# A change to a kernel

A Trainium2 kernel in raw Bass. Each change is traced through the code before it is run; then its result is given, and at the end why.

## The inputs

The reference program's inputs, by name, type and shape:

~~~text
L0_attn_x: float32 [16, 512, 128]
L0_attn_qkv_w: float32 [384, 128]
L0_attn_qkv_b: float32 [384]
L0_attn_proj_w: float32 [128, 128]
L0_attn_proj_b: float32 [128]
L0_ffn_router_w: float32 [160, 128]
L0_ffn_expert_bias: float32 [160]
L0_ffn_w_gate: float32 [160, 64, 128]
L0_ffn_w_down: float32 [160, 128, 64]
L0_ffn_w_gate_shared: float32 [64, 128]
L0_ffn_w_down_shared: float32 [128, 64]
L0_c: float32 [16, 128]
L0_wmod: float32 [128, 768]
~~~

## The kernel

This version passes the check below. Parts that the changes do not touch are left out, as marked.

~~~python
from contextlib import ExitStack
import concourse.bass as bass
import concourse.mybir as mybir
from concourse.alu_op_type import AluOpType as ALU
F32, BF16, I32, U32 = mybir.dt.float32, mybir.dt.bfloat16, mybir.dt.int32, mybir.dt.uint32
ACT = mybir.ActivationFunctionType
AX = mybir.AxisListType
P = 128
NB, S, D = 16, 512, 128
NT = S // P
H, HD = 16, 8
NE, TOPK, INTER = 160, 8, 64
# ... lines 13 to 15 left out
PCOL = -(-NPAGE // P)
# ... lines 17 to 21 left out
SCALE = 1.0 / HD ** 0.5
NEG = -3.0e38
# ... lines 24 to 26 left out
TAKEN = float(2 ** 18)
TAKERS = NB * S * TOPK
FREE = 4 * GRP * P
class Events:
    def __init__(self, sem, names):
        self.sem, self.names, self.k = sem, names, 0
    def done(self, ins, name):
        assert self.names[self.k % len(self.names)] == name, (name, self.names[self.k % len(self.names)])
        self.k += 1
        ins.then_inc(self.sem, 1)
    def wait(self, eng, name, n):
        wait(eng, self.sem, n * len(self.names) + self.names.index(name) + 1)
def wait(eng, sem, value):
    if not isinstance(value, int) or value > 0:
        eng.wait_ge(sem, value)
    if not isinstance(value, int) and eng.engine == mybir.EngineType.SP:
        apart(eng)
def apart(eng):
    eng.nop(nofuse=True)
def merge(*streams):
    timed = []
    for order, (steps, start, end, *lag) in enumerate(streams):
        share = (end - start) / len(steps)
        for k, step in enumerate(steps):
            for j, (name, f) in enumerate(step.items()):
                at = start + share * (k + 0.5 + j * (lag[0] if lag else 0.9) / max(len(step) - 1, 1))
                timed.append((at, order, k, j, {name: f}))
    return [t[-1] for t in sorted(timed, key=lambda t: t[:4])]
def run(eng_name, eng, steps):
    for step in steps:
        if eng_name in step:
            step[eng_name](eng)
def build(nc, x, wts, bvec, brow, wexp, wds, const, constb, out):
    with ExitStack() as ctx:
        def sb(name, shape, dt=F32):
            return ctx.enter_context(nc.sbuf_tensor(name, shape, dt))
        def sem(name):
            return ctx.enter_context(nc.semaphore(name))
# ... lines 65 to 73 left out
        at = 0
        for name, width in (("wq", D), ("wqr", D), ("wk", D), ("wkr", D), ("wv", D), ("wp", D), ("rw", NE),
                            ("wmod", 6 * D), ("cT", NB), ("wgs", INTER), ("bq", 1), ("bqr", 1), ("bk", 1),
                            ("bkr", 1), ("bp", 1)):
            col[name] = w_all[:, at:at + width]
            at += width
        assert at == nw
        bv_bc = sb("bv_bc", [P, D])
        eb_row = sb("eb_row", [1, NE])
        wds_sb = sb("wds_sb", [INTER, D])
        c_all = sb("c_all", [P, const.shape[1]])
        cosT, sinT = c_all[:, 0:S], c_all[:, S:2 * S]
        ident = c_all[:, 2 * S:2 * S + P]
        iota_e = c_all[:, 2 * S + P:2 * S + P + NE]
# ... lines 88 to 95 stand in the diff
        oneb = sb("oneb", [P, S], BF16)
        mhalf = sb("mhalf", [P, NT])
        silu_c = sb("silu_c", [P, NB])
        sig_c = sb("sig_c", [P, NB])
        mod = sb("mod", [P, 6, NB])
        gsign = sb("gsign", [P, 2, NB])
        gabs = sb("gabs", [P, 2, NB])
        gneg = sb("gneg", [P, 2, NB])
        ga_bp = sb("ga_bp", [P, NB])
        xr = sb("xr", [P, NB * NT, D])
        vh = sb("vh", [P, NB, S])
        qm = sb("qm", [P, 2, 2, S], BF16)
        km = sb("km", [P, 2, 2, S], BF16)
        qe = sb("qe", [P, 2, 2, S], BF16)
        ke = sb("ke", [P, 2, 2, S], BF16)
        prob = sb("prob", [P, 20, S])
        v_ext = sb("v_ext", [P, NT, H, 32])
# ... lines 113 to 121 left out
        rest = sb("rest", [P, S])
        part = {"q": sb("q_part", [P, 3, S], BF16), "k": sb("k_part", [P, 3, S], BF16)}
        rmax = sb("rmax", [P, 2, 8, NT])
# ... lines 125 to 157 left out
        fill = sb("fill", [1, NE])
# ... lines 159 to 166 left out
        bank = [ctx.enter_context(nc.psum_tensor(f"bank{i}", [P, 512], F32)) for i in range(8)]
        MX, ST, PV, MA, MB = bank[0:2], bank[2:5], bank[5], bank[6], bank[7]
        s_const, s_x, s_zero, s_set, s_zfill, s_rest = (
            sem(n) for n in ("s_const", "s_x", "s_zero", "s_set", "s_zfill", "s_rest"))
        s_modd, s_modp, s_moda = sem("s_modd"), sem("s_modp"), sem("s_moda")
        pre_d = Events(sem("pre_d"), ["stats", "aggr", "var", "xn", "q_a", "q_b", "q", "k_a", "k_b", "k", "v"])
        pre_g = Events(sem("pre_g"), ["rstd", "q_rest", "q_3", "k_rest", "k_3"])
        pre_a = Events(sem("pre_a"), ["hT", "q_1", "q_2", "k_1", "k_2"])
        pre_p = Events(sem("pre_p"), ["T", "q_a", "q_b", "k_a", "k_b", "v"])
        s_store = {"q": sem("s_store_q"), "k": sem("s_store_k")}
        s_mxp, s_mxd = sem("s_mxp"), sem("s_mxd")
        fin_d = Events(sem("fin_d"), ["m1", "rest", "m2", "m3"])
# ... lines 179 to 185 stand in the diff
        post_d = Events(sem("post_d"), ["x1", "stats", "aggr", "var", "xn", "v8", "i8", "cut", "chosen",
                                        "w1", "w2", "w3", "w4", "w5", "total", "total_i", "full_i", "newp", "endp",
                                        "curd0", "jump0", "jump", "openrow", "filled", "fill", "curd1", "curd2", "cur", "nextp",
                                        "step0", "zs0", "place0", "pos0", "step1", "zs1", "place1", "pos1",
                                        "pos_s", "base", "ids", "wts", "row_of"])
        post_g = Events(sem("post_g"), ["rstd"])
        s_scat = sem("s_scat")
        s_ends = sem("s_ends")
        s_tab, s_tabd, s_tabp = sem("s_tab"), sem("s_tabd"), sem("s_tabp")
        s_out = sem("s_out")
        SETDONE = 13
        def plain_rows(e, n):
            for d, src in ((qd, zerob), (kd, oneb)):
                e.dma_start(d[bass.ds(n, 1), :, MAXROW:64].rearrange("o a r (g t) -> (r g) (o a) t", t=S),
                            src[:, :].rearrange("p (o t) -> p o t", o=1).broadcast_to([P, 2, S])).then_inc(s_rest, 16)
        setup = [
            {"sp": lambda e: [
# ... lines 203 to 205 left out
                e.dma_start(cb_all[:, :], constb).then_inc(s_const, 16),
# ... lines 207 to 213 left out
            {"pool": lambda e: [
                e.memset(v_ext[:, :, :, :], 0.0).then_inc(s_zero, 1),
                e.wait_ge(s_zero, 1),
                e.memset(v_ext[:, :, :, HD:HD + 1], 1.0).then_inc(s_zero, 1)],
             "dve": lambda e: [
# ... lines 219 to 223 left out
                e.memset(fill[:, :], 0.0).then_inc(s_set, 1),
# ... lines 225 to 232 left out
            {"act": lambda e: [e.wait_ge(s_const, 96),
                               e.activation(sig_c[:, :], col["cT"], ACT.Exp, scale=-1.0).then_inc(s_moda, 1)]},
            {"dve": lambda e: [e.wait_ge(s_moda, 1),
                               e.tensor_scalar(sig_c[:, :], sig_c[:, :], 1.0, None, ALU.add).then_inc(s_modd, 1),
# ... lines 237 to 243 left out
            {"dve": lambda e: [
# ... lines 245 to 247 left out
                e.tensor_scalar(gsign[:, :, :], mod[:, 2::3, :], 0.0, 2.0, ALU.is_ge, ALU.mult).then_inc(s_modd, 1),
# ... lines 249 to 252 left out
                e.scalar_tensor_tensor(out=mod[:, 2::3, :], in0=gsign[:, :, :], scalar=-1.0, in1=gabs[:, :, :],
                                       op0=ALU.add, op1=ALU.mult).then_inc(s_modd, 1),
                e.tensor_scalar(mod[:, 1::3, :], mod[:, 1::3, :], 1.0, None, ALU.add).then_inc(s_modd, 1),
# ... lines 256 to 259 left out
        def xtile(n, t):
            return xr[:, bass.ds(n * NT + t, 1), :].rearrange("p o d -> p (o d)")
        def seq(n):
            return xr[:, bass.ds(n * NT, NT), :]
        def mcol(j, n):
            return mod[:, j, bass.ds(n, 1)]
        def x_loads(first, last):
            return [{"sp": lambda e: e.dma_start(
                xr[:, first * NT:last * NT, :].rearrange("p (n t) d -> p n t d", t=NT),
                x[first:last].rearrange("n (t p) d -> p n t d", p=P)).then_inc(s_x, 16)}]
# ... lines 270 to 276 left out
        def first_clears():
            return [{"sp": lambda e, z=z: [e.wait_ge(s_set, SETDONE), clear(e, z)]} for z in range(Z0)]
        def clears(n):
            return [{"sp": lambda e, z=z: clear(e, n * ZN + (Z0 - ZN + z))} for z in range(ZN)]
        def pre(n):
# ... lines 282 to 318 left out
            def modulate(e):
                pre_p.wait(e, "T", n)
                pre_a.done(e.activation(hT[:, :], MA[:, :], ACT.Identity, bias=mcol(0, n), scale=mcol(1, n)), "hT")
            steps.append({"dve": norm, "pe": tr, "act": modulate})
            stores = []
            for w, prev in (("q", None), ("k", "q")):
                def proj_a(e, w=w, prev=prev):
                    if prev is None:
                        pre_a.wait(e, "hT", n)
                    else:
                        pre_d.wait(e, prev + "_b", n)
                    pre_p.done(e.matmul(MA[:, :], col["w" + w], hT[:, :], start=True, stop=True), w + "_a")
                def rope_a(e, w=w):
# ... lines 332 to 334 left out
                    pre_d.done(e.scalar_tensor_tensor(out=rot_a[:, :], in0=MA[:, :], scalar=col["b" + w], in1=cosT,
                                                      op0=ALU.add, op1=ALU.mult), w + "_a")
# ... lines 337 to 339 left out
                def rope_b(e, w=w):
                    pre_p.wait(e, w + "_b", n)
                    pre_d.done(e.scalar_tensor_tensor(out=rot_b[:, :], in0=MA[:, :], scalar=col["b" + w + "r"],
                                                      in1=sinT, op0=ALU.add, op1=ALU.mult), w + "_b")
                def turned(e, w=w):
                    pre_d.wait(e, w + "_b", n)
                    pre_g.wait(e, "k_rest" if w == "q" else "q_rest", n - 1 if w == "q" else n)
                    pre_d.done(e.tensor_tensor(full[:, :], rot_a[:, :], rot_b[:, :], ALU.add), w)
                def part1(e, w=w):
                    pre_d.wait(e, w, n)
                    wait(e, s_store[w], 16 * 6 * n)
                    pre_a.done(e.activation(part[w][:, 0, :], full[:, :], ACT.Identity), w + "_1")
                def rest1(e, w=w):
                    pre_a.wait(e, w + "_1", n)
                    pre_g.wait(e, "k_3" if w == "q" else "q_3", n - 1 if w == "q" else n)
                    pre_g.done(e.tensor_tensor(rest[:, :], full[:, :], part[w][:, 0, :], ALU.subtract),
                               w + "_rest")
                def part2(e, w=w):
                    pre_g.wait(e, w + "_rest", n)
                    pre_a.done(e.activation(part[w][:, 1, :], rest[:, :], ACT.Identity), w + "_2")
                def part3(e, w=w):
                    pre_a.wait(e, w + "_2", n)
                    pre_g.done(e.tensor_tensor(part[w][:, 2, :], rest[:, :], part[w][:, 1, :], ALU.subtract),
                               w + "_3")
                def store(e, w=w):
                    pre_g.wait(e, w + "_3", n)
                    stacks = (qd if w == "q" else kd)[bass.ds(n, 1)].rearrange("o a r (g t) -> (o a) r g t", t=S)
                    for first, parts in (Q_RUNS if w == "q" else K_RUNS):
                        m = len(parts)
                        for par in range(2):
                            dst = stacks[par, first * 8:(first + m) * 8].rearrange("(s r) g t -> (r g) s t", s=m)
                            src = part[w][par * 64:(par + 1) * 64, parts[0]:parts[0] + (1 if w == "q" else m), :]
                            e.dma_start(dst, src.broadcast_to([64, m, S]) if w == "q" and m > 1 else src) \
# ... lines 373 to 377 left out
                stores.append({"sp": store})
# ... lines 379 to 381 left out
                    last = e.matmul(MA[:, t * P:(t + 1) * P], hT[:, t * P:(t + 1) * P], col["wv"],
                                    start=True, stop=True)
                pre_p.done(last, "v")
            def v_keep(e):
                pre_p.wait(e, "v", n)
                pre_d.done(e.tensor_tensor(
                    vh[:, bass.ds(n, 1), :].rearrange("p o (t d) -> p (o t) d", d=D),
                    MA[:, :].rearrange("p (t d) -> p t d", d=D),
                    bv_bc[:, :].rearrange("p (o d) -> p o d", o=1).broadcast_to([P, NT, D]), ALU.add), "v")
# ... lines 391 to 447 stand in the diff
                fin_d.done(e.scalar_tensor_tensor(out=rmax_rest[:, :], in0=flat, scalar=-1.0,
                                                  in1=rmax_part[:, 0, :], op0=ALU.mult, op1=ALU.subtract), "rest")
                fin_d.wait(e, "rest", n)
                fin_d.done(e.tensor_copy(rmax_part[:, 1, :], rmax_rest[:, :]), "m2")
                fin_d.wait(e, "m2", n)
                fin_d.done(e.tensor_tensor(rmax_part[:, 2, :], rmax_rest[:, :], rmax_part[:, 1, :],
                                           ALU.subtract), "m3")
            mx_b = MX[0][:, :].bitcast(BF16)
            def turn(e):
                fin_d.wait(e, "m3", n)
                apart(e)
                for j in range(3):
                    last = e.transpose(mx_b[0:64, j * P:(j + 1) * P], rmax_part[:, j, :], identb)
                last.then_inc(s_finp, 1)
            def keep(e):
                e.wait_ge(s_finp, n + 1)
                wait(e, s_mstore, 32 * n)
                e.activation(rmax_T[:, :], mx_b[0:64, 0:3 * P], ACT.Identity).then_inc(s_fina, 1)
            def store(e):
                wait(e, s_fina, n + 1)
                for par in range(2):
                    dst = qd[bass.ds(n, 1), par].rearrange("o r t -> (o r) t")[MAXROW:MAXROW + 3, :]
# ... lines 470 to 519 stand in the diff
                def take(e):
                    e.wait_ge(s_pv, 4 * n + c + 1)
                    wait(e, s_ot, 4 * n + c - 1)
                    e.activation(oT[:, c % 2, :], PV[:, :], ACT.Identity).then_inc(s_ov, 1)
                def turn(e):
                    e.wait_ge(s_ov, 4 * n + c + 1)
                    for t in range(NT):
                        last = e.transpose(PV[:, t * P:(t + 1) * P], oT[:, c % 2, t * P:(t + 1) * P], ident)
                    last.then_inc(s_ot, 1)
                def norm(e):
                    heads = PV[:, :].rearrange("p (t g d) -> p t g d", t=NT, g=4)
                    e.wait_ge(s_ot, 4 * n + c + 1)
                    wait(e, s_on, 4 * n + c)
                    e.reciprocal(rden[:, :, :], heads[:, :, :, HD]).then_inc(s_rd, 1)
                    e.wait_ge(s_rd, 4 * n + c + 1)
                    if c == 0:
                        post_p.wait(e, "onT", n - 1)
                    e.tensor_tensor(onorm[:, :, 32 * c:32 * c + 32].rearrange("p t (g d) -> p t g d", g=4),
# ... lines 538 to 577 stand in the diff
                post_a.wait(e, "h2", n)
                wait(e, s_zfill, 16 * (Z0 + ZN * n))
                apart(e)
            e.indirect_dma_start(
                out=pages, in_=h2[:, t, :], in_offset=None,
                out_offset=bass.IndirectOffsetOnAxis(ap=pos_s[:, t * TOPK + k:t * TOPK + k + 1], axis=0),
            ).then_inc(s_scat, 16)
        def post(n):
            steps = []
# ... lines 587 to 593 left out
            def on_keep(e):
                P_.wait(e, "onT", n)
                D_.wait(e, "pos1", n - 1)
                A_.done(e.activation(onT, MB[:, :], ACT.Identity), "onT")
# ... lines 598 to 601 left out
            def gate(e):
                P_.wait(e, "proj", n)
                A_.done(e.activation(att, MB[:, :], ACT.Identity, bias=ga_bp[:, bass.ds(n, 1)],
                                     scale=mcol(2, n)), "att")
# ... lines 606 to 611 left out
            def residual(e):
                P_.wait(e, "attT", n)
                D_.done(e.tensor_tensor(seq(n), seq(n), MB[:, :].rearrange("p (t d) -> p t d", d=D), ALU.add), "x1")
            def measure(e):
                D_.wait(e, "x1", n)
                apart(e)
# ... lines 618 to 621 left out
                apart(e)
# ... lines 623 to 626 left out
                D_.done(e.tensor_scalar(var2[:, :], mv2[:, :, 1], EPS, None, ALU.add), "var")
# ... lines 628 to 637 left out
            def turn(e):
# ... lines 639 to 642 left out
            def modulate(e):
                P_.wait(e, "h2T", n)
                A_.done(e.activation(h2T[:, :], MB[:, :], ACT.Identity, bias=mcol(3, n), scale=mcol(4, n)), "h2T")
                wait(e, s_vx, 4 * (n + 1))
                A_.done(e.activation(vh[:, bass.ds(n, 1), :].rearrange("p o t -> p (o t)"), MB[:, :],
                                     ACT.Identity, bias=mcol(3, n), scale=mcol(4, n)), "h2T_keep")
            steps.append({"dve": norm, "pe": turn, "act": modulate})
# ... lines 650 to 720 left out
                ("fill", lambda e: e.scalar_tensor_tensor(out=fill[:, :], in0=newp[:, :], scalar=-float(P),
                                                          in1=total[:, :], op0=ALU.mult, op1=ALU.add)),
# ... lines 723 to 728 left out
            def page_op(e, k):
# ... lines 730 to 732 left out
                elif name not in ("openrow", "filled"):
# ... lines 734 to 743 left out
            def spread_keep(e):
                P_.wait(e, "bc", n)
                D_.wait(e, "place1", n - 1)
                A_.done(e.activation(page_bc[:, :, :].rearrange("p a k -> p (a k)"), MB[:, 0:2 * NE],
                                     ACT.Identity), "bc")
            def ends_store(e):
                D_.wait(e, "endp", n)
                e.dma_start(ends_d[:, bass.ds(n * NE, NE)], endp[:, :]).then_inc(s_ends, 16)
            for k in range(0, len(paging), 3):
                steps.append({"dve": lambda e, k=k: [page_op(e, kk) for kk in range(k, min(k + 3, len(paging)))]})
            steps.append({"pe": spread, "act": spread_keep, "sp": ends_store})
            for half in range(2):
                def rank(e, half=half):
# ... lines 757 to 760 left out
                    for k in range(2):
                        dst = MB[:, k * NE:(k + 1) * NE]
                        e.matmul(dst, onesb[0:1, :], filled[:, :], start=True, stop=False)
                        for t in range(2 * half + k):
                            e.matmul(dst, onesb, chosen[:, t, :], start=False, stop=False)
                        last = e.matmul(dst, upper, chosen[:, 2 * half + k, :], start=False, stop=True)
                    P_.done(last, f"z{half}")
                def where(e, half=half):
                    z = MB[:, 0:2 * NE].rearrange("p (t k) -> p t k", k=NE)
                    wide = [page_bc[:, a:a + 1, :].broadcast_to([P, 2, NE]) for a in range(2)]
                    P_.wait(e, f"z{half}", n)
                    A_.wait(e, "bc", n)
                    D_.done(e.scalar_tensor_tensor(out=step_p[:, :, :], in0=z, scalar=TAKEN, in1=wide[0],
                                                   op0=ALU.is_ge, op1=ALU.mult), f"step{half}")
                    if half == 1:
                        D_.wait(e, "pos0", n)
                    D_.done(e.tensor_tensor(place[:, :, :], z, wide[1], ALU.add), f"zs{half}")
                    D_.wait(e, f"zs{half}", n)
                    D_.done(e.tensor_tensor(place[:, :, :], place[:, :, :], step_p[:, :, :], ALU.add), f"place{half}")
                def pick(e, half=half):
                    D_.wait(e, f"place{half}", n)
                    apart(e)
# ... lines 783 to 785 left out
                steps.append({"pe": rank, "dve": where})
                steps.append({"dve": pick})
# ... lines 788 to 792 left out
            def back_keep(e):
                P_.wait(e, "h2", n)
                wait(e, s_scat, 16 * NT * TOPK * n)
                A_.done(e.activation(h2[:, :, 0:D], MB[:, :].rearrange("p (t d) -> p t d", d=D), ACT.Identity), "h2")
            steps.append({"pe": back, "act": back_keep})
            def keep(e):
                D_.wait(e, "pos1", n)
                wait(e, s_scat, 16 * NT * TOPK * n)
                D_.done(e.tensor_scalar(pos_s[:, :], pos8[:, :, :].rearrange("p t k -> p (t k)"), -TAKEN, None, ALU.add), "pos_s")
                D_.done(e.tensor_copy(h2[:, :, BASE], row_of[:, :]), "base")
                D_.done(e.tensor_scalar(h2[:, :, IDS:WTS], i8[:, :, :], float(P), None, ALU.mult), "ids")
                D_.done(e.scalar_tensor_tensor(
                    out=h2[:, :, WTS:ROW], in0=sg[:, :, :], scalar=2.5,
                    in1=sg_sum[:, :].rearrange("p (t o) -> p t o", o=1).broadcast_to([P, NT, TOPK]),
                    op0=ALU.mult, op1=ALU.mult), "wts")
                D_.wait(e, "base", n)
                D_.done(e.tensor_scalar(row_of[:, :], row_of[:, :], float(S * TOPK), None, ALU.add), "row_of")
            steps.append({"dve": keep})
            return steps
        def scatters(n):
# ... lines 813 to 826 stand in the diff
                    streams.append((x_loads(2, 4) if i == -1 else x_loads(4, 9) + x_loads(9, NB), 0.1, 0.6))
            else:
                streams.append((clears(i), 0.3, 0.7))
            if pre_ and not (isinstance(i, int) and i == -2):
                streams.append(([{"sp": lambda e: plain_rows(e, i + 2)}], 0.05, 0.05))
            if pre_:
                streams.append((pre(i + 2), 0.0, 0.85))
                streams.append((max_loads(i + 2, (0, 1)), 0.93, 0.96))
            if post_:
                streams.append((post(i - 1), 0.0, 0.97))
            if scat_:
                streams.append((scatters(i - 2), 0.0, 0.8))
            return merge(*streams)
        small = sb("small", [P, 4, PCOL])
        tab = qm[0:1, :, :, :].rearrange("p a h t -> p (a h t)").bitcast(I32)[:, 0:PCOL * P]
        page_expert = km[:, :, :, :].rearrange("p a h t -> p (a h t)").bitcast(F32)[:, 0:NPAGE]
        table_i = sb("table_i", [P, PCOL], I32)
        arena = prob[:, :, :].rearrange("p a b -> p (a b)")
# ... lines 845 to 851 left out
        y_sb = v_ext[:, :, :, :].rearrange("p t h d -> p (t h d)").rearrange("p (g j d) -> p g j d", g=4, j=GRP)
# ... lines 853 to 857 left out
        s_xl = [sem(f"s_xl{g}") for g in range(4)]
        s_ys = [sem(f"s_ys{g}") for g in range(4)]
        s_T, s_XT, s_G, s_H, s_Y, s_YD, s_YA = (sem(n) for n in ("s_T", "s_XT", "s_G", "s_H", "s_Y", "s_YD", "s_YA"))
        own_d = Events(sem("own_d"), ["hit", "hit_k", "hit_w", "rank", "set", "w", "place", "row"])
        LAST = NB - 1
        table = [
            {"sp": lambda e: [
                e.wait_ge(s_ends, 16 * NB),
                wait(e, s_pv, 4 * NB),
                e.dma_start(ends_bc, ends_d[0, :].partition_broadcast(P)).then_inc(s_tab, 16)]},
            {"dve": lambda e: [
                e.wait_ge(s_tab, 16),
                post_d.wait(e, "row_of", LAST),
                [e.tensor_scalar(ends_junk[:, c, :], ends_bc, page_no[:, c:c + 1], 0.0, ALU.is_le, ALU.add,
                                 accum_out=small[:, 0, c:c + 1]) for c in range(PCOL)],
                [e.tensor_scalar(junk[:, c, 0:NB], ends_bc.rearrange("p (n k) -> p n k", k=NE)[:, :, NE - 1],
                                 page_no[:, c:c + 1], 0.0, ALU.is_le, ALU.add,
                                 accum_out=small[:, 1, c:c + 1]) for c in range(PCOL)][-1].then_inc(s_tabd, 1),
                e.wait_ge(s_tabd, 1),
                e.scalar_tensor_tensor(out=small[:, 2, :], in0=small[:, 1, :], scalar=-float(NE), in1=small[:, 0, :],
                                       op0=ALU.mult, op1=ALU.add).then_inc(s_tabd, 1),
# ... lines 879 to 884 left out
                e.tensor_tensor(small[:, 0, :], small[:, 0, :], small[:, 2, :], ALU.add).then_inc(s_tabd, 1),
# ... lines 886 to 888 left out
            {"sp": lambda e: [
# ... lines 890 to 904 left out
        def b_rows(G):
            return pages[bass.ds(G * GRP * P, GRP * P), :].rearrange("(j p) d -> p j d", p=P)
        def b_load(k):
            def f(e):
                _, wrow = nc.values_load_multi_w_load_instructions(
                    tab[0:1, bass.ds(k * 4 * GRP, 4 * GRP)], engines=[mybir.EngineType.SP],
                    min_val=0, max_val=(NE - 1) * P,
                    skip_runtime_bounds_check_because="every entry is a count, at least 0, and cut at the last expert")
                for g in range(4):
# ... lines 914 to 917 left out
                    for j in range(GRP):
                        e.dma_start(w_in[:, g, j, :], wexp[bass.ds(wrow[g * GRP + j], P), :]).then_inc(s_xl[g], 16)
# ... lines 920 to 934 left out
        def b_steps(k, which):
            steps = []
            for g in which:
                G = b_group(k, g)
                first = isinstance(k, int) and k == 0
# ... lines 940 to 1008 left out
                step = {}
# ... lines 1010 to 1030 left out
        s_gbd, s_gbp, s_gba = (sem(n) for n in ("s_gbd", "s_gbp", "s_gba"))
        s_sum, s_tot, s_gated, s_fin, s_shp, s_sha = (
            sem(n) for n in ("s_sum", "s_tot", "s_gated", "s_fin", "s_shp", "s_sha"))
        s_y8 = [sem("s_y8_0"), sem("s_y8_1")]
        s_o = [sem("s_o0"), sem("s_o1")]
        ones_sq = sb("ones_sq", [P, P])
        diag4 = xn2[:, :, :]
        def gates():
            steps = [{"dve": lambda e: [e.memset(ones_sq[:, :], 1.0).then_inc(s_gbd, 1)]}]
            for q in range(4):
# ... lines 1041 to 1053 left out
                def take(e, q=q):
                    e.wait_ge(s_gbp, q + 1)
                    e.activation(gb_bc[:, 4 * q:4 * q + 4, :].rearrange("p a d -> p (a d)"), bank[7][:, :],
                                 ACT.Identity).then_inc(s_gba, 1)
# ... lines 1058 to 1082 left out
        def sums(n, b, k):
            def total_(e):
                e.wait_ge(s_y8[b], 16 * (k + 1))
                wait(e, s_gated, n - 1)
                e.tensor_reduce(total_y[b].rearrange("p (t d) -> p t d", d=D),
                                y8[b].rearrange("p (t k d) -> p t d k", t=NT, k=TOPK), AX.X, ALU.add).then_inc(s_sum, 1)
                e.wait_ge(s_sum, n + 1)
                e.wait_ge(s_shp, 2 * n + 2)
                e.tensor_tensor(total_y[b], total_y[b], bank[2 * b + 1][:, :], ALU.add).then_inc(s_tot, 1)
            def gate(e):
                wait(e, s_tot, n + 1)
                wait(e, s_o[b], 16 * k)
                e.tensor_tensor(o_sb[b].rearrange("p (t d) -> p t d", d=D), total_y[b].rearrange("p (t d) -> p t d", d=D),
                                gb_bc[:, bass.ds(n, 1), :].broadcast_to([P, NT, D]), ALU.mult).then_inc(s_gated, 1)
                wait(e, s_gated, n + 1)
                e.tensor_tensor(o_sb[b].rearrange("p (t d) -> p t d", d=D), o_sb[b].rearrange("p (t d) -> p t d", d=D),
                                seq(n), ALU.add).then_inc(s_fin, 1)
# ... lines 1100 to 1104 left out
        def stage_c(e, name):
# ... lines 1106 to 1111 left out
            def pair(k, more=True):
                for b in range(2):
                    n = 2 * k + b
                    sum_, put = sums(n, b, k)
                    run(name, e, [shared(n, b), sum_] + ([y8_load(n + 2, b, k + 1)] if more else []) + [put])
            pair(0)
            with e.Fori(1, NB // 2 - 1) as k:
                pair(k)
            pair(NB // 2 - 1, more=False)
            if name == "sp":
                for b in range(2):
                    e.wait_ge(s_o[b], 16 * NB // 2)
        def program(name):
            def f(e):
                run(name, e, setup)
                run(name, e, turn_a(-2, ex_=False, mx_=False, post_=False, scat_=False))
                run(name, e, turn_a(-1, ex_=False, post_=False, scat_=False))
# ... lines 1129 to 1133 left out
                run(name, e, turn_a(NB - 1, pre_=False, mx_=False))
# ... lines 1135 to 1137 left out
                if name == "sp":
# ... lines 1139 to 1160 left out
        block.sync(program("sp"))
# ... lines 1162 to 1165 left out
def kernel(L0_attn_x, L0_attn_qkv_w, L0_attn_qkv_b, L0_attn_proj_w, L0_attn_proj_b, L0_ffn_router_w,
           L0_ffn_expert_bias, L0_ffn_w_gate, L0_ffn_w_down, L0_ffn_w_gate_shared, L0_ffn_w_down_shared,
           L0_c, L0_wmod):
    import ml_dtypes
    import numpy as np
    import concourse.bacc as bacc
    from concourse.bass_utils import run_bass_kernel_spmd
    a = lambda v: np.asarray(v)
    qkv_w, qkv_b = a(L0_attn_qkv_w), a(L0_attn_qkv_b)
    h2, par, d = np.arange(8), np.arange(2), np.arange(HD)
    order = ((2 * h2[None, None, :] + par[:, None, None]) * HD + d[None, :, None]).reshape(-1)
    turned = ((2 * h2[None, None, :] + par[:, None, None]) * HD + ((d + HD // 2) % HD)[None, :, None]).reshape(-1)
    wq, wk, wv = qkv_w[0:D], qkv_w[D:2 * D], qkv_w[2 * D:3 * D]
    bq, bk, bv = qkv_b[0:D], qkv_b[D:2 * D], qkv_b[2 * D:3 * D]
    wts = np.concatenate([
        wq[order].T, wq[turned].T, wk[order].T, wk[turned].T, wv.T, a(L0_attn_proj_w).T, a(L0_ffn_router_w).T,
        a(L0_wmod), a(L0_c).T, a(L0_ffn_w_gate_shared).T, bq[order][:, None], bq[turned][:, None],
        bk[order][:, None], bk[turned][:, None], a(L0_attn_proj_b)[:, None]], axis=1)
    wg, wd = a(L0_ffn_w_gate).transpose(0, 2, 1), a(L0_ffn_w_down).transpose(0, 2, 1)
    wexp = np.concatenate([wg, np.concatenate([wd, wd], axis=1)], axis=2).reshape(NE * P, WROW)
    freqs = (1.0 / 10000.0 ** (np.arange(HD // 2, dtype=np.float32) / np.float32(HD // 2))).astype(np.float32)
    angle = np.arange(S, dtype=np.float32)[:, None] * freqs[None, :]
    dd = order % HD
    cos = np.cos(angle).astype(np.float32).T[dd % (HD // 2)]
    sin = np.sin(angle).astype(np.float32).T[dd % (HD // 2)] * np.where(dd < HD // 2, -1.0, 1.0)[:, None]
    page_no = np.arange(PCOL)[None, :] * P + np.arange(P)[:, None]
    row_0 = (np.arange(NT)[None, :] * P + np.arange(P)[:, None]) * TOPK
    row_free = TAKERS + np.arange(GRP * P).reshape(P, GRP)
# ... lines 1194 to 1201 stand in the diff
    nc = bacc.Bacc("TRN2", target_bir_lowering=False, num_devices=1)
    ins = [nc.dram_tensor(k, v.shape, mybir.dt.from_np(v.dtype), kind="ExternalInput").ap()
           for k, v in arrays.items()]
    out = nc.dram_tensor("out", (NB, S, D), F32, kind="ExternalOutput").ap()
    build(nc, *ins, out)
    return run_bass_kernel_spmd(nc, [arrays], core_ids=[0]).results[0]["out"]
~~~

## The check

Each version is built for the chip and then run in the instruction-level simulator with its race detector on. The run must end, and the outputs must be finite and agree with the reference within bounds. A version can fail by a data race, a semaphore race, a deadlock, NaN or inf, wrong values, a read of memory that it has not written, or a refusal by the build. The simulator fills memory that was never written with NaN and refuses most reads of bytes that still belong to an earlier tile. The race detector takes semaphore waits and drains, with what follows from them, as order. Queue order serves between TensorE's matmuls and transposes, except in the row-tile case below; on another engine it does not order a compute instruction's write after an earlier compute instruction's read, whatever the distance. It also counts as data races, when nothing orders them, two engines on one PSUM bank and 32-partition quadrant, reads included; two matmuls from different row tiles of one tiling mode into one bank and quadrant; and two Pool instructions in which different Q7 cores both read or both write the same 16 partitions, the cores being counted from each operand's start partition. A wait on an engine's compute instruction covers its earlier compute instructions. Most reads of SBUF or PSUM bytes last written under another tensor's name are refused, padding included.

## Change 1, to the kernel above

~~~diff
--- before.py
+++ after.py
@@ -88,8 +88,10 @@
         page_no = c_all[:, 2 * S + P + NE:2 * S + P + NE + PCOL]
         o_ = 2 * S + P + NE + PCOL
         row_0, row_free = c_all[:, o_:o_ + NT], c_all[:, o_ + NT:o_ + NT + GRP]
-        cb_all = sb("cb_all", [P, 5 * P], BF16)
-        mask_q, mask_k, identb, upper, onesb = (cb_all[:, i * P:(i + 1) * P] for i in range(5))
+        cb_all = sb("cb_all", [P, 7 * P], BF16)
+        identb, upper, onesb = (cb_all[:, i * P:(i + 1) * P] for i in range(3))
+        mask_w = cb_all[:, 3 * P:7 * P]
+        masked = sb("masked", [P, 2, S], BF16)
         ones_row = sb("ones_row", [1, P])
         zero_row = sb("zero_row", [1, NE])
         zerob = sb("zerob", [P, S], BF16)
@@ -179,7 +181,7 @@
         s_finp, s_fina, s_mstore = sem("s_finp"), sem("s_fina"), sem("s_mstore")
         s_ldm = [sem(f"s_ldm{c}") for c in range(4)]
         s_lde = [sem(f"s_lde{c}") for c in range(4)]
-        s_exp, s_exa = sem("s_exp"), sem("s_exa")
+        s_exp, s_exa, s_msk = sem("s_exp"), sem("s_exa"), sem("s_msk")
         s_pv, s_ov, s_ot, s_rd, s_on, s_vx = (sem(n) for n in ("s_pv", "s_ov", "s_ot", "s_rd", "s_on", "s_vx"))
         post_p = Events(sem("post_p"), ["onT", "proj", "attT", "h2T", "log0", "log1", "cnt", "bc", "z0", "z1", "h2"])
         post_a = Events(sem("post_a"), ["onT", "att", "h2T", "h2T_keep", "log0", "log1", "sig", "bc", "h2"])
@@ -391,57 +393,57 @@
             steps.insert(len(steps) - 1, {"pe": v_proj, "dve": v_keep})
             steps = steps[:7] + stores[0:1] + steps[7:] + stores[1:2]
             return steps
-        def max_units(c):
-            heads = [(h, par) for par in range(2) for h in range(2)]
-            units = [(3, [hp]) for hp in heads] + [(2, [hp]) for hp in heads]
-            units += [(1, [(0, par), (1, par)]) for par in range(2)]
-            return units + [(0, [(0, par), (1, par)]) for par in range(2)]
-        NU = 12
+        UNITS = 10
+        def unit_half(u, pieces):
+            if u >= 8:
+                return [(0,) + pieces[2][0], (1,) + pieces[2][1]]
+            return [(u // 4,) + p for p in pieces[u % 4 // 2]]
+        MAX_PIECES = (((3, 0),), ((2, 0), (0, 3 * P)), ((1, 0), (1, 2 * P)))
+        EXP_PIECES = (((0, 0),), ((1, 0), (3, 3 * P)), ((2, 0), (2, 2 * P)))
         def max_loads(n, quads):
             def load(e, c):
                 if c == 0:
                     wait(e, s_rest, 32 * (n + 1))
                 for w in "qk":
                     wait(e, s_store[w], 16 * 6 * (n + 1))
-                wait(e, s_mxp, n * 4 * NU + (c - 1) * NU)
+                wait(e, s_mxp, n * 4 * UNITS + (c - 1) * UNITS)
                 e.dma_start(qm[:, c % 2, :, :].rearrange("p h t -> p (h t)"), stack(qd, n, c)).then_inc(s_ldm[c], 16)
                 e.dma_start(km[:, c % 2, :, :].rearrange("p h t -> p (h t)"), stack(kd, n, c)).then_inc(s_ldm[c], 16)
             return [{"sp": lambda e, c=c: load(e, c)} for c in quads]
-        def mx(n):
-            steps = []
-            for c in range(4):
-                for u, (i, heads) in enumerate(max_units(c)):
-                    g = c * NU + u
-                    width = (i + 1) * P
-                    def scores(e, c=c, u=u, i=i, heads=heads, g=g, width=width):
-                        if u == 0:
-                            e.wait_ge(s_ldm[c], 32 * (n + 1))
-                        if g < 2:
-                            wait(e, s_fina, n)
-                        else:
-                            wait(e, s_mxd, n * 4 * NU + g - 1)
-                        for k, (h, par) in enumerate(heads):
-                            rows_ = slice(64 * par, 64 * par + 64)
-                            e.matmul(MX[g % 2][:, k * width:(k + 1) * width],
-                                     qm[rows_, c % 2, h, i * P:(i + 1) * P], km[rows_, c % 2, h, 0:width],
-                                     start=True, stop=True)
-                            last = e.matmul(MX[g % 2][:, (k + 1) * width - P:(k + 1) * width], identb, mask_q,
-                                            start=False, stop=True, skip_group_check=True)
-                        last.then_inc(s_mxp, 1)
-                    def reduce(e, c=c, i=i, heads=heads, g=g, width=width):
-                        e.wait_ge(s_mxp, n * 4 * NU + g + 1)
-                        if g == 0:
-                            fin_d.wait(e, "rest", n - 1)
-                        h, par = heads[0]
-                        e.tensor_reduce(rmax[:, par, 2 * c + h:2 * c + h + len(heads), i],
-                                        MX[g % 2][:, 0:len(heads) * width].rearrange("p (k w) -> p k w", w=width),
-                                        AX.X, ALU.max).then_inc(s_mxd, 1)
-                    steps.append({"pe": scores, "dve": reduce})
-                    if u == 1 and c in (1, 2):
-                        steps += max_loads(n, [c + 1])
+        def max_unit(n, g):
+            c, u = divmod(g, UNITS)
+            par = 1 - u % 2
+            rows_ = slice(64 * par, 64 * par + 64)
+            pieces = unit_half(u, MAX_PIECES)
+            def begin(e):
+                if u == 0:
+                    e.wait_ge(s_ldm[c], 32 * (n + 1))
+                if g < 2:
+                    wait(e, s_fina, n)
+                else:
+                    wait(e, s_mxd, n * 4 * UNITS + g - 1)
+            def product(e, k):
+                h, i, c0 = pieces[k]
+                last = e.matmul(MX[g % 2][:, c0:c0 + (i + 1) * P], qm[rows_, c % 2, h, i * P:(i + 1) * P],
+                                km[rows_, c % 2, h, 0:(i + 1) * P], start=True, stop=True, skip_group_check=True)
+                if k == len(pieces) - 1:
+                    last.then_inc(s_mxp, 1)
+            def reduce(e):
+                e.wait_ge(s_mxp, n * 4 * UNITS + g + 1)
+                if g == 0:
+                    fin_d.wait(e, "rest", n - 1)
+                apart(e)
+                for h, i, c0 in pieces:
+                    last = e.tensor_tensor_reduce(
+                        out=masked[:, g % 2, c0:c0 + (i + 1) * P], in0=MX[g % 2][:, c0:c0 + (i + 1) * P],
+                        in1=mask_w[:, S - (i + 1) * P:S], scale=1.0, scalar=NEG, op0=ALU.add, op1=ALU.max,
+                        accum_out=rmax[:, par, 2 * c + h, i:i + 1])
+                last.then_inc(s_mxd, 1)
+            return begin, product, len(pieces), reduce
+        def max_end(n):
             def split(e):
                 flat = rmax[:, :, :, :].rearrange("p a h i -> p (a h i)")
-                e.wait_ge(s_mxd, (n + 1) * 4 * NU)
+                e.wait_ge(s_mxd, (n + 1) * 4 * UNITS)
                 wait(e, s_finp, n)
                 fin_d.done(e.tensor_scalar(rmax_part[:, 0, :], flat, -1.0, None, ALU.mult), "m1")
                 fin_d.wait(e, "m1", n)
@@ -470,50 +472,86 @@
                     e.dma_start(dst.rearrange("r (g t) -> g r t", t=P),
                                 rmax_T[32 * par:32 * par + 32, :].rearrange("g (r t) -> g r t", t=P)) \
                      .then_inc(s_mstore, 16)
-            steps.append({"dve": split, "pe": turn, "act": keep, "sp": store})
-            return steps
+            return {"dve": split, "pe": turn, "act": keep, "sp": store}
         def stack(d, n, c):
             return d[bass.ds(n, 1)].rearrange("o a r t -> (o a r) t")[:, 2 * c * S:(2 * c + 2) * S]
-        EU = 10
         def exp_place(h, par, j):
-            if j == 0:
-                return 4 * par + 2 * h, 0
-            if j == 1:
-                return 4 * par + 2 * h + 1, 0
-            if j == 3:
-                return 4 * par + 2 * h + 1, 3 * P
-            return 8 + par, 2 * P * h
+            if j == 2:
+                return 8 + par, 2 * P * h
+            return (0 if j == 0 else 4) + 2 * h + par, 3 * P if j == 3 else 0
         def exp_loads(n, quads):
             def load(e, c):
                 wait(e, s_mstore, 32 * (n + 1))
-                wait(e, s_exp, n * 4 * EU + (c - 1) * EU)
+                wait(e, s_exp, n * 4 * UNITS + (c - 1) * UNITS)
                 e.dma_start(qe[:, c % 2, :, :].rearrange("p h t -> p (h t)"), stack(qd, n, c)).then_inc(s_lde[c], 16)
                 e.dma_start(ke[:, c % 2, :, :].rearrange("p h t -> p (h t)"), stack(kd, n, c)).then_inc(s_lde[c], 16)
             return [{"sp": lambda e, c=c: load(e, c)} for c in quads]
-        def ex(n):
-            steps = []
-            def prev_user(g):
-                if g >= 3:
-                    return 3
-                return g + 4 * EU - max(k for k in range(4 * EU) if k % 3 == g % 3)
+        def exp_unit(n, g):
+            c, u = divmod(g, UNITS)
+            par = u % 2
+            rows_ = slice(64 * par, 64 * par + 64)
+            pieces = unit_half(u, EXP_PIECES)
+            prev = 3 if g >= 3 else g + 4 * UNITS - max(k for k in range(4 * UNITS) if k % 3 == g % 3)
+            def begin(e):
+                if u == 0:
+                    e.wait_ge(s_lde[c], 32 * (n + 1))
+                wait(e, s_exa, n * 4 * UNITS + g - prev + 1)
+            def product(e, k):
+                h, j, c0 = pieces[k]
+                last = e.matmul(ST[g % 3][:, c0:c0 + S - j * P], ke[rows_, c % 2, h, j * P:(j + 1) * P],
+                                qe[rows_, c % 2, h, j * P:S], start=True, stop=True, skip_group_check=True)
+                if k == len(pieces) - 1:
+                    last.then_inc(s_exp, 1)
+            def expo(e):
+                e.wait_ge(s_exp, n * 4 * UNITS + g + 1)
+                if u == 0:
+                    wait(e, s_pv, 4 * n + c - 1)
+                slot = (c % 2) * UNITS + exp_place(pieces[0][0], par, pieces[0][1])[0]
+                e.activation(prob[:, slot, :], ST[g % 3][:, :], ACT.Exp, scale=SCALE).then_inc(s_exa, 1)
+            return begin, product, len(pieces), expo
+        def past(e, part_, dims):
+            e.affine_select(part_, part_, pattern=[[0, n] for n in dims] + [[1, P]], compare_op=ALU.is_ge, fill=0.0,
+                            base=0, channel_multiplier=-1).then_inc(s_msk, 1)
+        def causal(n, c):
+            b = (c % 2) * UNITS
+            def first(e):
+                e.wait_ge(s_exa, n * 4 * UNITS + c * UNITS + 8)
+                apart(e)
+                past(e, prob[:, b:b + 8, 0:P], [8])
+                past(e, prob[:, b + 4:b + 8, 3 * P:S], [4])
+            def rest_(e):
+                e.wait_ge(s_exa, n * 4 * UNITS + (c + 1) * UNITS)
+                apart(e)
+                past(e, prob[:, b + 8:b + 10, :].rearrange("p a (h q) -> p (a h) q", h=2)[:, :, 0:P], [4])
+            return first, rest_
+        def pair(*units):
+            def pe(e):
+                for begin, product, _, _ in units:
+                    begin(e)
+                    product(e, 0)
+                for _, product, n, _ in units:
+                    if n > 1:
+                        product(e, 1)
+            return pe
+        def attend(n):
             def pv(c):
                 def vx(e):
                     wait(e, s_pv, 4 * (n - 1) + c + 1)
                     if isinstance(n, int) and n == 0:
                         e.wait_ge(s_zero, 2)
                     pre_d.wait(e, "v", n)
-                    e.tensor_copy(v_ext[:, :, 4 * c:4 * c + 4, 0:HD],
-                                  vh[:, bass.ds(n, 1), :].rearrange("p o (t h d) -> p (o t) h d", t=NT, d=HD)
-                                  [:, :, 4 * c:4 * c + 4, :]).then_inc(s_vx, 1)
+                    e.activation(v_ext[:, :, 4 * c:4 * c + 4, 0:HD],
+                                 vh[:, bass.ds(n, 1), :].rearrange("p o (t h d) -> p (o t) h d", t=NT, d=HD)
+                                 [:, :, 4 * c:4 * c + 4, :], ACT.Identity).then_inc(s_vx, 1)
                 def product(e, j):
                     if j == 0:
-                        e.wait_ge(s_exa, n * 4 * EU + (c + 1) * EU)
+                        e.wait_ge(s_msk, 3 * (4 * n + c + 1))
                         e.wait_ge(s_vx, 4 * n + c + 1)
                         wait(e, s_on, 4 * n + c)
                     for g in range(4):
                         u, c0 = exp_place(g // 2, g % 2, j)
                         last = e.matmul(PV[32 * g:32 * g + 32, j * P:S], v_ext[:, j, 4 * c + g, :],
-                                        prob[:, (c % 2) * EU + u, c0:c0 + S - j * P],
+                                        prob[:, (c % 2) * UNITS + u, c0:c0 + S - j * P],
                                         start=(j == 0), stop=(j == NT - 1), skip_group_check=True)
                     if j == NT - 1:
                         last.then_inc(s_pv, 1)
@@ -538,40 +576,50 @@
                                     heads[:, :, :, 0:HD],
                                     rden[:, :, :].rearrange("p t (g o) -> p t g o", o=1)
                                     .broadcast_to([P, NT, 4, HD]), ALU.mult).then_inc(s_on, 1)
-                return [{"pool": vx}] + [{"pe": lambda e, j=j: product(e, j)} for j in range(NT)] \
+                return [{"act": vx}] + [{"pe": lambda e, j=j: product(e, j)} for j in range(NT)] \
                     + [{"act": take}, {"pe": turn, "dve": norm}]
-            todo = []
-            for c in range(4):
-                units = {}
-                for par in range(2):
-                    for h in range(2):
-                        for j in range(NT):
-                            u, c0 = exp_place(h, par, j)
-                            units.setdefault(u, []).append((h, par, j, c0))
-                for u in range(EU):
-                    g = c * EU + u
-                    def scores(e, c=c, u=u, g=g, pieces=units[u]):
-                        if u == 0:
-                            e.wait_ge(s_lde[c], 32 * (n + 1))
-                        wait(e, s_exa, n * 4 * EU + g - prev_user(g) + 1)
-                        for (h, par, j, c0) in pieces:
-                            rows_ = slice(64 * par, 64 * par + 64)
-                            e.matmul(ST[g % 3][:, c0:c0 + S - j * P], ke[rows_, c % 2, h, j * P:(j + 1) * P],
-                                     qe[rows_, c % 2, h, j * P:S], start=True, stop=True)
-                            last = e.matmul(ST[g % 3][:, c0:c0 + P], identb, mask_k, start=False, stop=True,
-                                            skip_group_check=True)
-                        last.then_inc(s_exp, 1)
-                    def expo(e, c=c, u=u, g=g):
-                        e.wait_ge(s_exp, n * 4 * EU + g + 1)
-                        if u == 0:
-                            wait(e, s_pv, 4 * n + c - 1)
-                        e.activation(prob[:, (c % 2) * EU + u, :], ST[g % 3][:, :], ACT.Exp, scale=SCALE) \
-                         .then_inc(s_exa, 1)
-                    steps.append({"pe": scores, "act": expo})
+            return pv
+        LEAD = 8
+        def core(ne, nm):
+            steps, todo = [], []
+            both = ne is not None and nm is not None
+            pv = attend(ne) if ne is not None else None
+            todo_m = list(range(4 * UNITS)) if nm is not None else []
+            todo_e = list(range(4 * UNITS)) if ne is not None else []
+            def m_loads(gs):
+                for g in gs:
+                    if g in (UNITS + 1, 2 * UNITS + 1):
+                        steps.extend(max_loads(nm, [g // UNITS + 1]))
+            def e_after(gs):
+                for g in gs:
+                    c, u = divmod(g, UNITS)
+                    if u in (7, 9):
+                        steps.append({"pool": causal(ne, c)[0 if u == 7 else 1]})
                     if c > 0 and u >= 1 and todo:
                         steps.append(todo.pop(0))
-                todo += pv(c)
-            return steps + todo
+                    if u == UNITS - 1:
+                        todo.extend(pv(c))
+            while todo_m or todo_e:
+                gm, ge = [], []
+                if todo_m and (not both or len(todo_m) > 4 * UNITS - LEAD):
+                    gm, todo_m = todo_m[:2], todo_m[2:]
+                elif todo_m:
+                    gm, todo_m, ge, todo_e = todo_m[:1], todo_m[1:], todo_e[:1], todo_e[1:]
+                else:
+                    ge, todo_e = todo_e[:2], todo_e[2:]
+                units_m, units_e = [max_unit(nm, g) for g in gm], [exp_unit(ne, g) for g in ge]
+                step = {"pe": pair(*units_m, *units_e)}
+                if units_m:
+                    step["dve"] = lambda e, us=units_m: [u[3](e) for u in us]
+                if units_e:
+                    step["act"] = lambda e, us=units_e: [u[3](e) for u in us]
+                steps.append(step)
+                m_loads(gm)
+                e_after(ge)
+                if gm and not todo_m:
+                    steps.append(max_end(nm))
+                    steps.extend(exp_loads(nm, (0,)))
+            return steps + todo + (exp_loads(nm, (1,)) if nm is not None else [])
         def scatter(e, n, t, k):
             if t == 0 and k == 0:
                 post_d.wait(e, "wts", n)
@@ -813,14 +861,11 @@
             return [{"pool": lambda e, t=t, k=k: scatter(e, n, t, k)} for t in range(NT) for k in range(TOPK)]
         def turn_a(i, ex_=True, pre_=True, mx_=True, post_=True, scat_=True):
             streams = []
+            if ex_ or mx_:
+                streams.append((core(i if ex_ else None, i + 1 if mx_ else None), 0.0, 0.97, 0.95))
             if ex_:
-                streams.append((ex(i), 0.0, 0.97, 0.95))
                 streams.append((exp_loads(i, (2,)), 0.27, 0.27))
                 streams.append((exp_loads(i, (3,)), 0.52, 0.52))
-            if mx_:
-                streams.append((mx(i + 1), 0.02, 0.86, 0.95))
-                streams.append((exp_loads(i + 1, (0,)), 0.9, 0.9))
-                streams.append((exp_loads(i + 1, (1,)), 0.975, 0.975))
             if isinstance(i, int) and i <= 0:
                 streams.append((first_clears()[(0, 1, 5)[i + 2]:(1, 5, Z0)[i + 2]], 0.2, 0.9))
                 if i > -2:
@@ -1194,8 +1239,8 @@
     const = np.concatenate([cos, sin, np.eye(P), np.tile(np.arange(NE), (P, 1)), page_no, row_0, row_free],
                            axis=1).astype(np.float32)
     r, c = np.arange(P)[:, None], np.arange(P)[None, :]
-    constb = np.concatenate([np.where(c > r, -1e9, 0.0), np.where(r > c, -1e9, 0.0), np.eye(P), (r < c) + TAKEN * (r == c),
-                             np.ones((P, P))], axis=1).astype(ml_dtypes.bfloat16)
+    constb = np.concatenate([np.eye(P), (r < c) + TAKEN * (r == c), np.ones((P, P)), np.zeros((P, S - P)),
+                             np.where(c > r, -1e9, 0.0)], axis=1).astype(ml_dtypes.bfloat16)
     arrays = {"x": a(L0_attn_x), "wts": wts, "bvec": bv, "brow": a(L0_ffn_expert_bias)[None, :],
               "wexp": wexp, "wds": a(L0_ffn_w_down_shared).T, "const": const, "constb": constb}
     arrays = {k: np.ascontiguousarray(v) for k, v in arrays.items()}
~~~

### Trace

**Step 1. Hunks in order.**
- Constants: `cb_all` goes from 5P to 7P columns. `mask_q` and `mask_k` go, `mask_w` (4P wide) and `masked` [P,2,S] BF16 arrive.
- Semaphores: `s_msk` is added.
- Max pass: `max_units`/`mx` become `max_unit`, 10 units per quad. Mask matmuls and `tensor_reduce` give way to `tensor_tensor_reduce`. Touches `MX`, `rmax`, `masked`, `s_mxp`, `s_mxd`, `s_ldm`.
- Exp pass: `ex` becomes `exp_unit`, `causal` (Pool `affine_select` on `prob`, `s_msk`) and `attend`. `vx` moves from Pool to ScalarE. `prob` slots are renumbered.
- `core` builds one stream for both passes, and `turn_a` uses it.
- `constb` is reordered.

**Step 2. Constants.** `constb` is now eye, upper, ones, zeros of S-P = 384 columns, triangle of 128: 384 + 384 + 128 = 896 = 7P. `identb, upper, onesb` take blocks 0 to 2, and `mask_w` takes columns 384:896. For block i the operand is `mask_w[:, S-(i+1)*P:S]`: i zero blocks, then the triangle `c > r`. MX has queries on partitions and keys along the free dimension, so the triangle masks the right keys. VectorE now reads `cb_all`; has it waited for that load? ScalarE waits `s_const` 96 before `sig_c`, and VectorE waits `s_moda`. Some of the loads are left out, but `constb` increments the same `s_const`, and 96 is six loads for the six visible tensors.

**Step 3. Coverage of `rmax`.** u 0,1 give (h0,i3); u 2,3 give (h0,i2) at 0:384 and (h0,i0) at 384:512; u 4 to 7 repeat for h1; u 8,9 give i1 for both heads at 0 and 256. `par = 1 - u % 2` covers both halves. All of `rmax[:, par, 2*c+h, i]` is written, with no bank overrun.

**Step 4. MX ordering and row tiles.** Both pieces of a unit use the same 64 rows, hence one row tile in one bank. Two units in one step use MX[0] and MX[1]. Unit g+2 has the same parity and waits `s_mxd` n*40+g+1, so unit g has been read. For g = 0,1 the wait is `s_fina` n, which follows the whole previous split. The end transpose into MX[0] waits "m3", which follows `s_mxd` (n+1)*40. The second `start=True` clears bits across the bank, by the Trainium skill's PSUM page, but not data; no accumulating matmul follows here, now that the mask matmuls are gone.

**Step 5. Is `masked` a write-write race on VectorE?** Slot g%2 is rewritten at g+2. That reduce waits `s_mxp` g+3, whose matmul waited for the completion of reduce g. At the turn boundary, `s_fina` carries the order. Pieces inside a unit are disjoint. Ordered by semaphores, not by the queue.

The rewrite of `rmax` at g = 0 waits "rest" n-1, after both reads of `flat`. The operands are one PSUM fp32 and one SBUF bf16, which VectorE allows. The accumulator is a max into F32, and a rounded maximum would only shift the softmax. `rmax` is later negated and split as before.

**Step 6. Exp units.** u 0,1: (h0,j0); u 2,3: (h0,j1) at 0:384 and (h0,j3) at 384:512; u 4 to 7: h1; u 8,9: j2 at 0 and 256. Every unit fills all 512 columns that `expo` reads. Slots are j0 at 2h+par (0..3), j1/j3 at 4+2h+par (4..7), j2 at 8+par, and `product` uses the same `exp_place`. ST[g%3] changes row tile from g to g+3, so queue order would not do; `begin` waits `s_exa` g-2, meaning unit g-3 was read. For g = 0,1,2 `prev` is 1,4,4, giving n*40, n*40-2, n*40-1: the last users 39, 37 and 38 are covered.

**Step 7. Causal selection.** The predicate is q - p >= 0, keeping queries not earlier than the key, as scores here have keys on partitions. `prob[:, b:b+8, 0:P]` holds the j0 and j1 diagonals, `[b+4:b+8, 3*P:S]` the j3 ones, and the merged view's first P of each 256 holds j2; strides 512 and 256 merge evenly. The first pair waits for u 7 (`+8`), the last for all ten. Three increments per quad meet `3 * (4*n + c + 1)`. SBUF operands are legal for Pool, the three regions are disjoint and all start at partition 0. Overwriting by `expo` two quads later waits `s_pv` 4n+c-1, and that product waited on `s_msk`. Could exp overflow before selection? Future scores are now unmasked, so it would take a scaled excess above about 88 over the row maximum. Selection replaces the value by 0 anyway, and input magnitudes are not printed. A small risk remains.

**Step 8. `vx` on ScalarE.** It waits `s_pv` 4(n-1)+c+1, the Pool memsets by `s_zero` 2 at n = 0, and `pre_d` "v". The later ScalarE write of `vh` still waits `s_vx` 4(n+1), so the same-engine write after read is guarded. The late alias `y_sb` of `v_ext` has left-out writers; the product waits `s_vx`, so `s_pv` 4*NB covers `vx`.

**Step 9. Deadlock: schedule of `core`, both parts.** Four lead steps run max 0..7, then 32 mixed steps, then four exp pairs; 81 steps in all. The load for max quad 2 follows unit 11 (waits units 0..9) and precedes 20; quad 3 follows 21 and precedes 30. Exp quad 2's load at 0.27 is near step 22; unit 9 is step 15 and unit 20 is step 37. The load at 0.52 is near step 43; unit 19 is step 35 and unit 30 is step 56. `exp_loads(nm, (0,))` needs exp units to 29, and 32 are done by then; quad 1's load comes at the end. Seven `todo` steps are popped in u 1..7, so the previous pv has finished before the next reuse of its slots.

**Step 10. Edge turns.** Turn -1 has only max pairs: loads after (10,11) and (20,21) are timely. Turn NB-1 has 56 steps: 0.27 is step 15.6, with unit 9 at step 5 and unit 20 at step 21; 0.52 is step 30, before unit 30 at step 35. Both hold. Paired units always have equal piece counts, so increments leave in unit order.

**Step 11. Weighing.** Growth is 2.5 KiB per partition, and the total cannot be formed. The riskiest new access is the reuse of `masked` by VectorE; `wait(e, s_mxd, n * 4 * UNITS + g - 1)` in `begin`, followed by the `s_mxp` wait, closes it. What remains is builder acceptance of the two new instructions and the magnitude of unmasked exponents. No certain fault was found; the forecast is a pass.

Verdict before the run: it passes the check (chance of passing: 77 in 100).

### Result

The version produced NaN or inf.

~~~text
NonfiniteError: dt.float32@bank2_set:[[512, 128], [1, 512]]_acted has 15 nonfinite elements, 0.02288818359375%
~~~

## Trying a fix

Step 7 named this fault: unmasked future scores overflow the exponential before selection. `bank2` is `ST[0]`, read whole by `expo`; 15 of its 128 x 512 values are 0.02288818359375%. A repair must bound the diagonal scores before Exp; a VectorE minimum leaves TensorE free of mask products.

~~~diff
--- before.py
+++ after.py
@@ -182,5 +182,5 @@
         s_ldm = [sem(f"s_ldm{c}") for c in range(4)]
         s_lde = [sem(f"s_lde{c}") for c in range(4)]
-        s_exp, s_exa, s_msk = sem("s_exp"), sem("s_exa"), sem("s_msk")
+        s_exp, s_exa, s_msk, s_cap = sem("s_exp"), sem("s_exa"), sem("s_msk"), sem("s_cap")
         s_pv, s_ov, s_ot, s_rd, s_on, s_vx = (sem(n) for n in ("s_pv", "s_ov", "s_ot", "s_rd", "s_on", "s_vx"))
         post_p = Events(sem("post_p"), ["onT", "proj", "attT", "h2T", "log0", "log1", "cnt", "bc", "z0", "z1", "h2"])
@@ -503,11 +503,16 @@
                 if k == len(pieces) - 1:
                     last.then_inc(s_exp, 1)
+            def cap(e):
+                e.wait_ge(s_exp, n * 4 * UNITS + g + 1)
+                for _, _, c0 in pieces:
+                    last = e.tensor_scalar(ST[g % 3][:, c0:c0 + P], ST[g % 3][:, c0:c0 + P], 64.0, None, ALU.min)
+                last.then_inc(s_cap, 1)
             def expo(e):
-                e.wait_ge(s_exp, n * 4 * UNITS + g + 1)
+                e.wait_ge(s_cap, n * 4 * UNITS + g + 1)
                 if u == 0:
                     wait(e, s_pv, 4 * n + c - 1)
                 slot = (c % 2) * UNITS + exp_place(pieces[0][0], par, pieces[0][1])[0]
                 e.activation(prob[:, slot, :], ST[g % 3][:, :], ACT.Exp, scale=SCALE).then_inc(s_exa, 1)
-            return begin, product, len(pieces), expo
+            return begin, product, len(pieces), (cap, expo)
         def past(e, part_, dims):
             e.affine_select(part_, part_, pattern=[[0, n] for n in dims] + [[1, P]], compare_op=ALU.is_ge, fill=0.0,
@@ -610,8 +615,7 @@
                 units_m, units_e = [max_unit(nm, g) for g in gm], [exp_unit(ne, g) for g in ge]
                 step = {"pe": pair(*units_m, *units_e)}
-                if units_m:
-                    step["dve"] = lambda e, us=units_m: [u[3](e) for u in us]
+                step["dve"] = lambda e, ms=units_m, es=units_e: [u[3](e) for u in ms] + [u[3][0](e) for u in es]
                 if units_e:
-                    step["act"] = lambda e, us=units_e: [u[3](e) for u in us]
+                    step["act"] = lambda e, us=units_e: [u[3][1](e) for u in us]
                 steps.append(step)
                 m_loads(gm)
~~~

Each diagonal block is cut at 64, so its scaled exponent stays below 23; allowed scores lie near or below 0 and keep their values, and `affine_select` still zeroes the rest. `s_exp`, `s_cap` and `s_exa` order TensorE, VectorE and ScalarE on each bank, and every new wait points back within its step. The cost is one more semaphore and no SBUF. The chief risk is a second fault in the Pool selection or later, which the early stop hid. Chance of passing: 80 in 100.

The patched version passed the check.

The run confirms the overflow and that VectorE's `cap` cures it: diagonal scores are bounded before Exp, and `affine_select` still zeroes the later keys. It also shows no second fault behind the first; the patched version was not run on a chip. Nothing of the change is taken back. Given up is the direct step from TensorE to ScalarE: `expo` now waits for VectorE, which gains 64 minimum instructions per sequence.

## Why change 1 failed

The deciding rule is the check's finiteness rule, which also counts inf in a value that a later select replaces. By the code, every overflowed future entry is selected away before `product`, which waits `s_msk`, so likely only the checker objects; the failing version was not run on a chip. In the passing kernel the matmul of `identb, mask_k` put -1e9 on later keys before `expo`.

The trace in hindsight. Step 7 found the place and let it go: "Selection replaces the value by 0 anyway". It assumed that only values reaching the product count, though the check's outcome includes inf on the way. It did see that future scores are now unmasked, but gave too little weight to the removed line `identb, mask_k` in `scores` beside a maximum taken over permitted keys alone. Those two printed facts leave future scores unbounded above; input magnitudes are not printed, so the size stayed open, but the point deserved first rank rather than "A small risk remains".

One sentence of step 10 is also false as a general claim: "Paired units always have equal piece counts". With `LEAD = 8`, the first mixed step joins max unit 8 (two pieces) with exp unit 0 (one piece). That is harmless, since they increment `s_mxp` and `s_exp`, and the pairs of one kind do have equal counts. Step 11 repeated the wrong weighing and named `masked` as the riskiest access. The counts of 81 and 56 steps hold, and the patched version adds no step to them.

To carry over. When a mask moves from before an exponential to after it, check whether the subtracted maximum covers the masked entries too; if not, they can overflow, and a check on intermediate values fails even though a later select zeroes them.
